# A change to a kernel

A Trainium2 kernel in Tile. Each change is traced through the code before it is run; then its result is given, and at the end why.

## The kernel

This version passes the check below. Parts that the changes do not touch are left out, as marked.

~~~python
import math
from contextlib import ExitStack
import numpy as np
import concourse.bacc as bacc
import concourse.bass as bass
import concourse.bass_utils as bass_utils
import concourse.tile as tile
from concourse import mybir
from concourse._compat import with_exitstack
from concourse.masks import make_identity
F32 = mybir.dt.float32
BF16 = mybir.dt.bfloat16
I32 = mybir.dt.int32
U32 = mybir.dt.uint32
AF = mybir.ActivationFunctionType
OP = mybir.AluOpType
AX = mybir.AxisListType
PSUM = bass.MemoryType.PSUM
DRAM = bass.MemoryType.DRAM
# ... lines 20 to 25 stand in the diff
KD = D // P
CH = 17
G = CH * P
TB = 4
TG = 7
TL = 5
# ... lines 32 to 36 left out
def network(ctx: ExitStack, tc: tile.TileContext, a, out, n_nodes: int, n_edges: int):
    nc = tc.nc
    NT = a["x"].shape[0] // NP
    NE, _, F = a["L0_ffn_W1"].shape
    KF = F // P
    J = n_edges // G
    MAXI = NT * (J + 1)
    IW = -(-MAXI // 512) * 512
    NG = -(-NT // TG)
    blocks = [(t, min(TB, NT - t)) for t in range(0, NT, TB)]
    const = ctx.enter_context(tc.tile_pool(name="const", bufs=1))
    dram = ctx.enter_context(tc.tile_pool(name="dram", bufs=1, space=DRAM))
    held = ctx.enter_context(tc.tile_pool(name="held", bufs=1))
    identf = const.tile([P, P], F32, name="identf")
# ... lines 51 to 54 left out
    nc.gpsimd.iota(iota_i, pattern=[[1, P]], base=0, channel_multiplier=0)
    iota = const.tile([P, P], F32, name="iota")
# ... lines 57 to 60 left out
    nc.gpsimd.iota(base_i, pattern=[[NP, NT]], base=0, channel_multiplier=0)
    tile_base = const.tile([P, NT], F32, name="tile_base")
    nc.vector.tensor_copy(tile_base, base_i)
    ones = const.tile([P, P], F32, name="ones")
    nc.vector.memset(ones, 1.0)
    eps = const.tile([P, 1], F32, name="eps")
    nc.vector.memset(eps, EPS)
    pidx = const.tile([P, 1], F32, name="pidx")
    diag = const.tile([P, P], F32, name="diag")
    nc.vector.scalar_tensor_tensor(
        diag, identf, 1.0, iota, op0=OP.mult, op1=OP.mult, accum_out=pidx
# ... lines 72 to 76 left out
    blank = held.tile([P, D + 2], F32, name="blank")
# ... lines 78 to 92 left out
    def row_to_all(pool, ap, name):
        n = 1
        for s in ap.shape:
            n *= s
        t = pool.tile([P, n], F32, name=name)
        nc.sync.dma_start(t, bass.AP(tensor=ap.tensor, offset=ap.offset, ap=[[0, P], [1, n]]))
        return t
    def edge_ranges():
        CW = -(-n_edges // P)
        with tc.tile_pool(name="rng", bufs=1) as pool, tc.tile_pool(
            name="rng_ps", bufs=2, space=PSUM
        ) as ps:
# ... lines 105 to 118 left out
            col = pool.tile([NT, 16], F32, name="col")
            c = lambda i: col[:, i : i + 1]
            def to_col(i, lhsT, rhs):
                p = ps.tile([P, 512], F32, name="p")
                nc.tensor.matmul(p[:NT, :1], lhsT, rhs, start=True, stop=True)
                nc.vector.tensor_copy(c(i), p[:NT, :1])
                return c(i)
            after = pool.tile([P, P], F32, name="after")
            nc.vector.memset(after, 0.0)
            nc.vector.tensor_copy(after[:, 0 : P - 1], identf[:, 1:P])
            upto = pool.tile([P, P], F32, name="upto")
# ... lines 130 to 211 left out
            it = pool.tile([NT, IW], F32, name="it")
            nc.vector.tensor_copy(it, ii)
            for w in range(0, IW, 512):
                step = pool.tile([NT, 512], F32, name="step", bufs=2)
# ... lines 216 to 228 left out
                to = pool.tile([1, 512], I32, name="to", bufs=2)
# ... lines 230 to 238 left out
        with tc.tile_pool(name="lst", bufs=2) as pool, tc.tile_pool(
            name="lst_ps", bufs=2, space=PSUM
        ) as ps:
# ... lines 242 to 268 left out
                pt = ps.tile([P, 4, P], F32, name="pt")
# ... lines 270 to 291 left out
    def normalize(pool, outs, ins, keep=None):
        n, p = len(ins), ins[0].shape[0]
        mv = keep if keep is not None else pool.tile([P, TB, 2], F32, name="mv")
        for j, x in enumerate(ins):
            st = pool.tile([P, 6], F32, name="st", bufs=4)
            nc.vector.bn_stats(st[:p], x)
            nc.vector.bn_aggr(mv[:p, j, :], st[:p])
        nc.scalar.activation(mv[:p, :n, 1:2], mv[:p, :n, 1:2], AF.Sqrt, bias=eps[:p])
        nc.vector.reciprocal(mv[:p, :n, 1:2], mv[:p, :n, 1:2])
        for j, (o, x) in enumerate(zip(outs, ins)):
            nc.vector.tensor_scalar(
                o, x, mv[:p, j, 0:1], mv[:p, j, 1:2], op0=OP.subtract, op1=OP.mult
            )
    def transpose_to(xT, ps, ins, func=AF.Copy):
        n, q = len(ins), ins[0].shape[0]
        for k in range(KD):
            pt = ps.tile([P, TB, P], F32, name="pt")
            for j, x in enumerate(ins):
                nc.tensor.transpose(pt[:, j, :q], x[:, k * P : (k + 1) * P], identf[:q, :q])
            nc.scalar.activation(
                xT[:, k, : n * q].rearrange("p (j q) -> p j q", q=q), pt[:, :n, :q], func
            )
# ... lines 314 to 323 left out
                    pr = pool.tile([P, D], F32, name="pr", bufs=2)
# ... lines 325 to 329 left out
    def cur_pools(st):
        return dict(
# ... lines 332 to 337 left out
            acc=st.enter_context(tc.tile_pool(name="e_acc", bufs=1, space=PSUM)),
# ... lines 339 to 355 left out
        for h, (lo, hi) in enumerate(parts):
# ... lines 357 to 376 left out
        own = pl["m"].tile([P, CH, P], F32, name="own")
# ... lines 378 to 512 left out
    def gat_edges(H, table, er, er_d, acc, after):
        d = D // H
        w = gat_width(H)
        HW = CH + 2
        HR = H * HW - 2
# ... lines 518 to 520 left out
        with ExitStack() as st:
            one = st.enter_context(tc.tile_pool(name="one", bufs=1))
            zp = st.enter_context(tc.tile_pool(name="z", bufs=4))
            big = st.enter_context(tc.tile_pool(name="big", bufs=2))
            sml = st.enter_context(tc.tile_pool(name="sml", bufs=3))
            ps = st.enter_context(tc.tile_pool(name="ps", bufs=2, space=PSUM))
# ... lines 527 to 564 left out
                s["pq"] = pq = ps.tile([P, 512], F32, name="pq")
                nc.scalar.copy(pq[:, X : X + CH], dl_all[:, t * CH : (t + 1) * CH])
                nc.scalar.copy(pq[:NP, X + CH : X + CH + 1], pidx[:NP])
                own = big.tile([NP, CH * P], BF16, name="own")
# ... lines 569 to 594 left out
            def cast(t):
                S[t]["wt"] = wt = big.tile([P, CH, NP], F32, name="wt")
                if H > 1:
                    nc.scalar.copy(wt, S[t]["oh"])
            def scores(t):
                s = S[t]
                el, er3 = slots[t % SLOTS], s["er3"]
                nc.scalar.copy(
                    el.rearrange("p (h c) -> p c h", h=H)[:, 1 : 1 + CH, :], s["z"][:, :, w : w + H]
                )
                pt = s["pq"][:HR, 0 : 3 * P]
                for i in range(3):
# ... lines 607 to 620 stand in the diff
                nc.vector.tensor_sub(v[:, 0], v[:, 0], v[:, 1])
                s["ex"] = ex = sml.tile([HR, P], F32, name="ex")
                nc.scalar.activation(ex, v[:, 0], AF.Exp)
            def back(t):
                s = S[t]
                nc.tensor.transpose(s["pq"][:, L : L + HR], s["ex"], identf[:HR, :HR])
            def scale(t):
                s = S[t]
                z, wt, pq = s["z"], s["wt"], s["pq"]
# ... lines 630 to 643 left out
            def add_up(t, c0, c1):
                if t < 0:
                    return
                s = S[t]
                if c0 == 0:
                    s["pacc"] = ps.tile([P, 512], F32, name="pacc", bufs=1)
                for c in range(c0, c1):
                    nc.tensor.matmul(
                        s["pacc"][:NP, 0:w], s["wt"][:, c, :], s["z"][:, c, 0:w],
                        start=(c == 0), stop=(c == CH - 1),
                    )
            def end(t):
                s = S[t]
                nc.vector.scalar_tensor_tensor(
                    s["old"], s["pacc"][:NP, 0:w], keep[:NP, t : t + 1], s["old"],
                    op0=OP.mult, op1=OP.add,
# ... lines 660 to 666 stand in the diff
                    S[t]["z"] = fetch(zp, table, w + H, t)
                    prefetch(t)
                far(0)
                near(0)
                far(1)
                for t in range(NT + 2):
                    here = t < NT
                    p = t - 1 if t <= NT else -1
                    if t + 3 < NT:
                        prefetch(t + 3)
                    if here:
# ... lines 678 to 692 stand in the diff
                        far(t + 2)
                    if t + 3 < NT:
                        S[t + 3]["z"] = fetch(zp, table, w + H, t + 3)
                    if 0 <= t - 2:
                        S[t - 2].clear()
    def mean_edges(table, acc, after):
        w = D + 1
        with ExitStack() as st:
            zp = st.enter_context(tc.tile_pool(name="z", bufs=3))
            big = st.enter_context(tc.tile_pool(name="big", bufs=2))
            sml = st.enter_context(tc.tile_pool(name="sml", bufs=3))
            ps = st.enter_context(tc.tile_pool(name="ps", bufs=2, space=PSUM))
# ... lines 705 to 748 left out
    src_all = lists.tile([P, NT * CH], I32, name="src_all")
    dl_all = lists.tile([P, NT * CH], F32, name="dl_all")
    w_all = lists.tile([P, NT * CH], F32, name="w_all")
    m_all = lists.tile([P, NT, 2], F32, name="m_all")
    table1 = dram.tile([NT * NP, gat_width(2) + 2], F32, name="table1")
    table2 = dram.tile([NT * NP, gat_width(1) + 1], F32, name="table2")
# ... lines 755 to 762 stand in the diff
    sums2 = dram.tile([(NT + TL) * NP + P - NP, gat_width(1)], F32, name="sums2")
    sums3 = dram.tile([(NT + TL) * NP + P - NP, D + 1], F32, name="sums3")
    with tc.tile_pool(name="g1w", bufs=1) as wpool, tc.tile_pool(name="g1", bufs=2) as work, tc.tile_pool(
        name="g1p", bufs=2, space=PSUM
    ) as ps:
# ... lines 768 to 770 left out
        for t0, n in blocks:
            xb = work.tile([NP, TB, D], F32, name="xb", bufs=3)
            nc.scalar.dma_start(xb[:, :n, :], x_in[:, t0 : t0 + n, :])
            normalize(work, [xb[:, j, :] for j in range(n)], [xb[:, j, :] for j in range(n)])
            xT = work.tile([P, KD, TB * NP], F32, name="xT")
            transpose_to(xT, ps, [xb[:, j, :] for j in range(n)])
            rows = work.tile([NP, TB, D + 4], F32, name="rows")
# ... lines 778 to 780 left out
                pz = ps.tile([P, 512], F32, name="pz")
# ... lines 782 to 791 left out
            nc.scalar.dma_start(
                table1[t0 * NP : (t0 + n) * NP, :].rearrange("(j p) w -> p j w", p=NP), rows[:, :n, :]
            )
        none = wpool.tile([NT, 2 * P], BF16, name="none")
        nc.vector.memset(none, 0.0)
        for v, k in ((er1_d, 6), (er2_d, 3)):
            nc.sync.dma_start(
                v[:, :, CH:, :].rearrange("t k c e -> t k (c e)"),
                none.unsqueeze(1).to_broadcast([NT, k, 2 * P]),
            )
        for v in (sums1, sums2, sums3):
            nc.sync.dma_start(
                v[NT * NP : (NT + TL) * NP, :].rearrange("(j p) w -> p j w", p=NP),
                blank[:NP, 0 : v.shape[1]].unsqueeze(1).to_broadcast([NP, TL, v.shape[1]]),
            )
            nc.sync.dma_start(v[(NT + TL) * NP :, :], blank[: P - NP, 0 : v.shape[1]])
    gat_general(2, table1, er1, sums1, m_all)
    with tc.tile_pool(name="g2w", bufs=1) as wpool:
        wl = gat_weights(wpool, a["L0_gnn_W2"], a["L0_gnn_al2"], a["L0_gnn_ar2"], 1)
        b1 = row_to_all(wpool, a["L0_gnn_b1"], "b1")
# ... lines 812 to 814 left out
        def after1(t, sums, sml, ps):
            d = D // 2
            v = sums.rearrange("p (h f) -> p h f", h=2)
            rs = sml.tile([NP, 2], F32, name="rs")
# ... lines 819 to 826 left out
            hT = sml.tile([P, KD, NP], F32, name="hT")
            def turn():
                pz = ps.tile([P, 512], F32, name="pz")
                pt = pz[:, 0 : KD * NP].rearrange("p (k q) -> p k q", k=KD)
                for k in range(KD):
                    nc.tensor.transpose(pt[:, k, :], hb[:, k * P : (k + 1) * P], identf[:NP, :NP])
                nc.scalar.activation(hT, pt, AF.Relu)
            def table_rows():
                pz = ps.tile([P, 512], F32, name="pz")
# ... lines 836 to 839 left out
                r = out_rows[t // TL % 2]
                nc.scalar.copy(r[:, t % TL, 1:], pz[:NP, 0 : D + 2])
                if t % TL == TL - 1:
                    t0 = t + 1 - TL
                    to = table2[t0 * NP : (t + 1) * NP, :].rearrange("(j p) w -> p j w", p=NP)
# ... lines 845 to 1093 stand in the diff
    colsum = tail.tile([P, KD, NT], F32, name="colsum")
    with tc.tile_pool(name="f2w", bufs=1) as wpool:
        w1 = wpool.tile([P, KD, D], F32, name="w1")
        w2 = wpool.tile([P, KD, D], F32, name="w2")
        nc.sync.dma_start(w1, a["L1_gnn_W1"].rearrange("(k p) f -> p k f", p=P))
        nc.sync.dma_start(w2, a["L1_gnn_W2"].rearrange("(k p) f -> p k f", p=P))
        b1r = wpool.tile([KD, P], F32, name="b1r")
        nc.sync.dma_start(b1r, a["L1_gnn_b1"].rearrange("(k p) -> k p", p=P))
        b1 = wpool.tile([P, KD], F32, name="b1")
        with tc.tile_pool(name="f2p", bufs=1, space=PSUM) as ps:
            pt = ps.tile([P, P], F32, name="pt")
            nc.tensor.transpose(pt[:, :KD], b1r, identf[:KD, :KD])
            nc.vector.tensor_copy(b1, pt[:, :KD])
        b2 = wpool.tile([1, D], F32, name="b2")
        nc.sync.dma_start(b2, a["L1_gnn_b2"].rearrange("(o d) -> o d", o=1))
        gamma = row_to_all(wpool, a["L1_gnn_gamma"], "gamma")
# ... lines 1110 to 1117 stand in the diff
            def network(sums):
                rs = sml.tile([NP, 1], F32, name="rs")
                nc.vector.tensor_scalar(rs, sums[:, D : D + 1], 1e-6, None, op0=OP.max)
                nc.vector.reciprocal(rs, rs)
                ag = sml.tile([NP, D], F32, name="ag")
                nc.scalar.activation(ag, sums[:, 0:D], AF.Copy, scale=rs)
                pt = ps.tile([P, KD, P], F32, name="pt", bufs=1)
# ... lines 1125 to 1128 left out
                ph = ps.tile([P, KD, P], F32, name="ph", bufs=1)
                hT = sml.tile([P, KD, NP], F32, name="hT")
# ... lines 1131 to 1137 left out
                py = ps.tile([P, 512], F32, name="py", bufs=1)
                nc.tensor.matmul(py[:NP, :D], ones[0:1, :NP], b2, start=True, stop=False)
                for f in range(KD):
                    nc.tensor.matmul(
                        py[:NP, :D], hT[:, f, :], w2[:, f, :], start=False, stop=(f == KD - 1)
                    )
                yb = sml.tile([NP, D], F32, name="yb")
                nc.vector.tensor_add(yb, x4[:, 0:D], py[:NP, :D])
# ... lines 1146 to 1153 stand in the diff
                nc.sync.dma_start(x6_d[rows, :], x6)
            def turn():
                pt = ps.tile([P, KD, P], F32, name="pt", bufs=1)
                for k in range(KD):
                    nc.tensor.transpose(pt[:, k, :NP], x6[:, k * P : (k + 1) * P], identf[:NP, :NP])
                nc.scalar.copy(x6T[:, :, rows], pt[:, :, :NP])
                real = min((t + 1) * NP, n_nodes)
                nc.vector.tensor_reduce(colsum[:, :, t : t + 1], x6T[:, :, t * NP : real], AX.X, OP.add)
# ... lines 1162 to 1164 left out
    with tc.tile_pool(name="f3w", bufs=1) as wpool, tc.tile_pool(name="f3", bufs=2) as work, tc.tile_pool(
        name="f3p", bufs=2, space=PSUM
    ) as ps, tc.tile_pool(name="f3h", bufs=3, space=PSUM) as ps_h:
# ... lines 1168 to 1172 left out
        beta = row_to_all(wpool, a["L1_ffn_beta"], "beta")
# ... lines 1174 to 1176 left out
        py = ps.tile([P, 512], F32, name="py")
# ... lines 1178 to 1192 left out
        nc.vector.tensor_scalar(load, lg, float(n_nodes), None, op0=OP.mult)
# ... lines 1194 to 1202 left out
        top = wpool.tile([1, 8], F32, name="top")
        nc.vector.max(top, lg)
        at = wpool.tile([1, 8], U32, name="at")
        nc.vector.max_index(at, top, lg)
        gate = wpool.tile([1, 2], F32, name="gate")
        nc.vector.tensor_copy(gate, top[:, 0:2])
        softmax(gate, 2, "sm3")
        py = ps.tile([P, 512], F32, name="py")
# ... lines 1211 to 1213 left out
        w1 = wpool.tile([P, 2, KD, F], F32, name="w1")
        w2 = wpool.tile([P, 2, KF, D], F32, name="w2")
        b1 = wpool.tile([P, 2 * KF], F32, name="b1")
        b2 = wpool.tile([1, 2, D], F32, name="b2")
# ... lines 1218 to 1227 left out
            pt = ps.tile([P, 512], F32, name="py")
# ... lines 1229 to 1236 left out
            hT = work.tile([P, 2 * KF, TB * P], F32, name="hT")
            for s in range(2):
                for f in range(KF):
                    ph = ps_h.tile([P, TB * P], F32, name="ph")
# ... lines 1241 to 1247 left out
            yb = work.tile([P, TB, D], F32, name="yb")
# ... lines 1249 to 1254 left out
                py = ps.tile([P, 512], F32, name="py")
# ... lines 1256 to 1275 left out
    src, dst = np.asarray(inputs["src"]), np.asarray(inputs["dst"])
    w = np.asarray(inputs["edge_weight"])
    n, e = x.shape[0], src.shape[0]
    rows = -(-n // NP) * NP
# ... lines 1280 to 1296 left out
~~~

## The check

Each version is built for the chip and then run in the instruction-level simulator with its race detector on. The run must end, and the outputs must be finite and agree with the reference within bounds. A version can fail by a data race, a semaphore race, a deadlock, NaN or inf, wrong values, a read of memory that it has not written, or a refusal by the build. The simulator fills memory that was never written with NaN and refuses most reads of bytes that still belong to an earlier tile. Tile gives a tile its slot at its first write; tiles of one tag take their slots in the order in which the code first writes them, while other ready work may be reordered; a deadlock over slots is found when the kernel is built. The race detector takes semaphore waits and drains, with what follows from them, as order. Queue order serves between TensorE's matmuls and transposes, except in the row-tile case below; on another engine it does not order a compute instruction's write after an earlier compute instruction's read, whatever the distance. It also counts as data races, when nothing orders them, two engines on one PSUM bank and 32-partition quadrant, reads included; two matmuls from different row tiles of one tiling mode into one bank and quadrant; and two Pool instructions in which different Q7 cores both read or both write the same 16 partitions, the cores being counted from each operand's start partition. A wait on an engine's compute instruction covers its earlier compute instructions. Most reads of SBUF or PSUM bytes last written under another tensor's name are refused, padding included.

## Change 1, to the kernel above

~~~diff
--- before.py
+++ after.py
@@ -20,6 +20,7 @@
 SP = mybir.EngineType.SP
 DVE = mybir.EngineType.DVE
 PE = mybir.EngineType.PE
+ACT = mybir.EngineType.Activation
 P = 128
 NP = 125
 D = 256
@@ -607,14 +608,14 @@
                     nc.tensor.transpose(pt[:, i * P : (i + 1) * P], el[:, i : i + HR], identf)
                 E = sml.tile([HR, P], F32, name="E")
                 nc.vector.tensor_reduce(E, er3.rearrange("r i e -> r e i"), AX.X, OP.add)
-                f = sml.tile([HR, 3 * P], F32, name="f")
+                f = sml.tile([HR, 3 * P], F32, name="f", bufs=2)
                 nc.vector.tensor_tensor_scan(f, s["mask"][:, 0 : 3 * P], pt, -BIG, op0=OP.add, op1=OP.max)
-                g = sml.tile([HR, 2 * P], F32, name="g")
+                g = sml.tile([HR, 2 * P], F32, name="g", bufs=2)
                 nc.vector.tensor_tensor_scan(
                     g[:, ::-1], s["mask"][:, 3 * P : P : -1], f[:, 3 * P - 1 : P - 1 : -1], -BIG,
                     op0=OP.add, op1=OP.max,
                 )
-                v = sml.tile([HR, 2, P], F32, name="v")
+                v = sml.tile([HR, 2, P], F32, name="v", bufs=2)
                 nc.vector.tensor_add(v[:, 0], pt[:, P : 2 * P], E)
                 nc.vector.tensor_add(v[:, 1], g[:, 0:P], E)
                 nc.vector.scalar_tensor_tensor(v, v, SLOPE, v, op0=OP.mult, op1=OP.max)
@@ -660,7 +661,7 @@
                 )
                 s["after"] = after(t, s["old"], sml, ps)
             def step(t, i):
-                if 0 <= t < NT:
+                if 0 <= t < NT and S[t]["after"][i]:
                     S[t]["after"][i]()
             with tc.manual_schedule():
                 for t in range(3):
@@ -678,15 +679,20 @@
                         cast(t)
                         scores(t)
                     step(t - 2, 0)
-                    add_up(p, 0, 9)
+                    add_up(p, 0, 4)
+                    step(t - 2, 1)
+                    add_up(p, 4, 8)
                     if here:
                         back(t)
-                    step(t - 2, 1)
-                    add_up(p, 9, CH)
+                    step(t - 2, 2)
+                    add_up(p, 8, 12)
                     if t + 1 < NT:
                         near(t + 1)
+                    step(t - 2, 3)
+                    add_up(p, 12, CH)
                     if here:
                         scale(t)
+                    step(t - 2, 4)
                     if 0 <= p:
                         end(p)
                     if t + 2 < NT:
@@ -755,8 +761,7 @@
     table3 = dram.tile([NT * NP, D + 1], F32, name="table3")
     er1_d = dram.tile([NT, 6, CH + 2, P], BF16, name="er1_d")
     er2_d = dram.tile([NT, 3, CH + 2, P], BF16, name="er2_d")
-    x2_d = dram.tile([NT * NP, D], F32, name="x2_d")
-    x3_d = dram.tile([NT * NP, D], F32, name="x3_d")
+    x2_d = dram.tile([NT * NP + P - NP, D], F32, name="x2_d")
     x5_d = dram.tile([NT * NP, D], F32, name="x5_d")
     x6_d = dram.tile([NT * NP, D], F32, name="x6_d")
     sums1 = dram.tile([(NT + TL) * NP + P - NP, gat_width(2)], F32, name="sums1")
@@ -799,6 +804,7 @@
                 v[:, :, CH:, :].rearrange("t k c e -> t k (c e)"),
                 none.unsqueeze(1).to_broadcast([NT, k, 2 * P]),
             )
+        nc.sync.dma_start(x2_d[NT * NP :, :], blank[: P - NP, 0:D])
         for v in (sums1, sums2, sums3):
             nc.sync.dma_start(
                 v[NT * NP : (NT + TL) * NP, :].rearrange("(j p) w -> p j w", p=NP),
@@ -845,249 +851,300 @@
                     for q in (slice(0, 112), slice(112, NP)):
                         nc.sync.dma_start(to[q], r[q, :, 0 : D + 2])
                     nc.scalar.copy(er2[:NP, t0 : t + 1, :], r[:, :, D + 2 :])
-            return turn, table_rows
+            return turn, None, table_rows, None, None
         gat_edges(2, table1, er1, er1_d, sums1, after1)
     gat_general(1, table2, er2, sums2, m_all)
-    with tc.tile_pool(name="g3w", bufs=1) as wpool:
+    N = NT * NP
+    EC = -(-N // P) + 1
+    NC = 512
+    MB = 2 * N // P + NE
+    assert NE * EC + NE <= NC and MB <= P
+    xn_d = dram.tile([N, D], F32, name="xn_d")
+    y_d = dram.tile([2 * N + NC * P, D], F32, name="y_d")
+    mix = tc.alloc_tile_pool(name="mix", bufs=1, side="right")
+    nc.sync.dma_start(y_d[2 * N : 2 * N + P - NP, :], blank[: P - NP, 0:D])
+    free = mix.tile([P, NE], F32, name="free")
+    nc.vector.tensor_scalar(free, iota[:, :NE], float(EC * P), None, op0=OP.mult)
+    with tc.tile_pool(name="g3w", bufs=1) as wpool, tc.tile_pool(name="g3p", bufs=1, space=PSUM) as ps_l:
         gb2 = row_to_all(wpool, a["L0_gnn_b2"], "gb2")
-        xbs = []
+        wg = wpool.tile([P, KD, NE], F32, name="wg")
+        nc.sync.dma_start(wg, a["L0_ffn_Wg"].rearrange("(k p) e -> p k e", p=P))
+        bg = wpool.tile([1, NE], F32, name="bg")
+        nc.sync.dma_start(bg, a["L0_ffn_bg"].rearrange("(o e) -> o e", o=1))
+        less = wpool.tile([P, P], F32, name="less")
+        nc.vector.tensor_scalar(less, iota, pidx, None, op0=OP.is_gt)
+        col_i = wpool.tile([P, NE * EC], I32, name="col_i")
+        nc.gpsimd.iota(col_i, pattern=[[P, NE * EC]], base=0, channel_multiplier=0)
+        col_f = wpool.tile([P, NE * EC], F32, name="col_f")
+        nc.vector.tensor_copy(col_f, col_i)
+        node_i = wpool.tile([P, 2, NT], I32, name="node_i")
+        nc.gpsimd.iota(node_i, pattern=[[N, 2], [NP, NT]], base=1, channel_multiplier=1)
+        node = wpool.tile([P, 2, NT], F32, name="node")
+        nc.vector.tensor_copy(node, node_i)
+        listed = ps_l.tile([P, 512], F32, name="listed")
+        batch = {}
         def after2(t, sums, sml, ps):
             if t % TL == 0:
                 xb = sml.tile([NP, TL, D], F32, name="xb", bufs=2)
                 nc.sync.dma_start(xb, x_in[:, t : t + TL, :])
                 nc.vector.tensor_add(xb, xb, gb2[:NP].unsqueeze(1).to_broadcast([NP, TL, D]))
-                xbs.append(xb)
-            xs = xbs[t // TL]
-            xb = xs[:, t % TL, :]
+                batch[t // TL] = xb, sml.tile([NP, TL, D], F32, name="xn", bufs=2)
+            xs, xns = batch[t // TL]
+            x2, xn = xs[:, t % TL, :], xns[:, t % TL, :]
             rs = sml.tile([NP, 1], F32, name="rs")
             nc.vector.tensor_scalar(rs, sums[:, 0:1], 1e-30, None, op0=OP.max)
             nc.vector.reciprocal(rs, rs)
+            xT = sml.tile([P, KD, NP], F32, name="xT", bufs=2)
+            pick = sml.tile([NP, 3, NE], F32, name="pick", bufs=2)
+            low = sml.tile([NP, 2, P], F32, name="low", bufs=2)
+            high = sml.tile([NP, 2, NE * EC], F32, name="high", bufs=1)
+            pz = []
             def add():
-                nc.vector.scalar_tensor_tensor(xb, sums[:, 1:], rs, xb, op0=OP.mult, op1=OP.add)
+                nc.vector.scalar_tensor_tensor(x2, sums[:, 1:], rs, x2, op0=OP.mult, op1=OP.add)
+                st = sml.tile([NP, 6], F32, name="st", bufs=2)
+                mv = sml.tile([NP, 2], F32, name="mv", bufs=2)
+                nc.vector.bn_stats(st, x2)
+                nc.vector.bn_aggr(mv, st)
+                nc.scalar.activation(mv[:, 1:2], mv[:, 1:2], AF.Sqrt, bias=eps[:NP])
+                nc.vector.reciprocal(mv[:, 1:2], mv[:, 1:2])
+                nc.vector.tensor_scalar(xn, x2, mv[:, 0:1], mv[:, 1:2], op0=OP.subtract, op1=OP.mult)
                 if t % TL == TL - 1:
-                    to = x2_d[(t + 1 - TL) * NP : (t + 1) * NP, :].rearrange("(j p) d -> p j d", p=NP)
-                    for q in (slice(0, 112), slice(112, NP)):
-                        nc.sync.dma_start(to[q], xs[q])
-            return add, lambda: None
+                    rows = slice((t + 1 - TL) * NP, (t + 1) * NP)
+                    for to, v in ((x2_d, xs), (xn_d, xns)):
+                        to = to[rows, :].rearrange("(j p) d -> p j d", p=NP)
+                        for q in (slice(0, 112), slice(112, NP)):
+                            nc.sync.dma_start(to[q], v[q])
+            def turn():
+                pz.append(ps.tile([P, 512], F32, name="pz", bufs=1))
+                pt = pz[0][:, 0 : KD * NP].rearrange("p (k q) -> p k q", k=KD)
+                for k in range(KD):
+                    nc.tensor.transpose(pt[:, k, :], xn[:, k * P : (k + 1) * P], identf[:NP, :NP])
+                nc.scalar.copy(xT, pt)
+            def gate():
+                pg = pz[0][:NP, 256 : 256 + NE]
+                for k in range(KD):
+                    nc.tensor.matmul(pg, xT[:, k, :], wg[:, k, :], start=(k == 0), stop=False)
+                nc.tensor.matmul(pg, ones[0:1, :NP], bg, start=False, stop=True)
+                gs = sml.tile([NP, NE], F32, name="gs", bufs=2)
+                nc.scalar.copy(gs, pg)
+                top = sml.tile([NP, 8], F32, name="top", bufs=2)
+                nc.vector.max(top, gs)
+                at = sml.tile([NP, 8], U32, name="at", bufs=2)
+                nc.vector.max_index(at, top, gs)
+                e2 = sml.tile([NP, 2], F32, name="e2", bufs=2)
+                nc.vector.tensor_copy(e2, at[:, 0:2])
+                nc.vector.tensor_tensor(
+                    pick[:, 0:2, :], iota[:NP, :NE].unsqueeze(1).to_broadcast([NP, 2, NE]),
+                    e2.unsqueeze(2).to_broadcast([NP, 2, NE]), OP.is_equal,
+                )
+                nc.vector.tensor_add(pick[:, 2, :], pick[:, 0, :], pick[:, 1, :])
+            def rank():
+                pr = pz[0][:, 272 : 272 + 2 * NE]
+                nc.tensor.matmul(pr[:NP, 0:NE], less[:NP, :NP], pick[:, 2, :], start=True, stop=True)
+                nc.tensor.matmul(pr[:, NE:], ones[:NP, :], pick[:, 2, :], start=True, stop=True)
+                at_row = sml.tile([NP, NE], F32, name="at_row", bufs=2)
+                nc.vector.tensor_add(at_row, free[:NP], pr[:NP, 0:NE])
+                pos = sml.tile([NP, 2], F32, name="pos", bufs=2)
+                for s in range(2):
+                    nc.vector.scalar_tensor_tensor(
+                        pick[:, s, :], pick[:, s, :], 1.0, at_row, op0=OP.mult, op1=OP.mult,
+                        accum_out=pos[:, s : s + 1],
+                    )
+                nc.vector.tensor_add(free, free, pr[:, NE:])
+                within = sml.tile([NP, 2], I32, name="within", bufs=2)
+                nc.vector.tensor_copy(within, pos)
+                nc.vector.tensor_single_scalar(within, within, P - 1, OP.bitwise_and)
+                nc.vector.tensor_sub(pos, pos, within)
+                nc.vector.tensor_tensor(
+                    low, iota[:NP].unsqueeze(1).to_broadcast([NP, 2, P]),
+                    within.unsqueeze(2).to_broadcast([NP, 2, P]), OP.is_equal,
+                )
+                for s in range(2):
+                    nc.vector.tensor_scalar(
+                        high[:, s, :], col_f[:NP], pos[:, s : s + 1], node[:NP, s, t : t + 1],
+                        op0=OP.is_equal, op1=OP.mult,
+                    )
+            def enter():
+                for s in range(2):
+                    nc.tensor.matmul(
+                        listed[:, 0 : NE * EC], low[:, s, :], high[:, s, :],
+                        start=(t + s == 0), stop=(t + s == NT),
+                    )
+            return add, turn, gate, rank, enter
         gat_edges(1, table2, er2, er2_d, sums2, after2)
-    CAP = NT * NP + P
-    MB = 2 * NT * NP // P + NE
-    xs_d = dram.tile([NE * CAP + NE * P, D], F32, name="xs_d")
-    ys_d = dram.tile([MB * P, D], F32, name="ys_d")
-    place = held.tile([NP, NT, 2], I32, name="place")
-    expert = held.tile([NP, NT, 2], F32, name="expert")
-    result = held.tile([NP, NT, 2], I32, name="result")
-    blk_e = held.tile([1, P], I32, name="blk_e")
-    blk_row = held.tile([1, P], I32, name="blk_row")
-    def unordered(inst, group):
-        tc.declare_no_dep(inst.ins, group=group, reason="they write different rows")
-        tc.add_to_no_dep_group(group, inst.ins)
-    with tc.tile_pool(name="f1w", bufs=1) as wpool:
+        found = mix.tile([P, NC], F32, name="found")
+        nc.vector.memset(found[:, NE * EC :], 0.0)
+        nc.vector.tensor_copy(found[:, 0 : NE * EC], listed[:, 0 : NE * EC])
+    with tc.tile_pool(name="f1w", bufs=1) as wpool, tc.tile_pool(name="f1x", bufs=3) as work, tc.tile_pool(
+        name="f1p", bufs=2, space=PSUM
+    ) as ps:
         w1 = wpool.tile([P, NE, KD, F], F32, name="w1")
         w2 = wpool.tile([P, NE, KF, D], F32, name="w2")
         for e in range(NE):
             nc.sync.dma_start(w1[:, e], a["L0_ffn_W1"][e].rearrange("(k p) f -> p k f", p=P))
-            nc.sync.dma_start(w2[:, e], a["L0_ffn_W2"][e].rearrange("(k p) f -> p k f", p=P))
-        with tc.tile_pool(name="f1a", bufs=1) as cpool, tc.tile_pool(name="f1", bufs=2) as work, tc.tile_pool(
-            name="f1p", bufs=2, space=PSUM
-        ) as ps:
-            wg = cpool.tile([P, KD, NE], F32, name="wg")
-            nc.sync.dma_start(wg, a["L0_ffn_Wg"].rearrange("(k p) e -> p k e", p=P))
-            bg = cpool.tile([1, NE], F32, name="bg")
-            nc.sync.dma_start(bg, a["L0_ffn_bg"].rearrange("(o e) -> o e", o=1))
-            less = cpool.tile([P, P], F32, name="less")
-            nc.vector.tensor_scalar(less, iota, pidx, None, op0=OP.is_gt)
-            upto = cpool.tile([P, P], F32, name="upto")
-            nc.vector.tensor_scalar(upto, iota, pidx, None, op0=OP.is_ge)
-            after = cpool.tile([P, P], F32, name="after")
-            nc.vector.memset(after, 0.0)
-            nc.vector.tensor_copy(after[:, 0 : P - 1], identf[:, 1:P])
-            free = cpool.tile([P, NE], F32, name="free")
-            nc.vector.tensor_scalar(free, iota[:, :NE], float(CAP), None, op0=OP.mult)
-            zero = cpool.tile([P, D], F32, name="zero")
-            nc.vector.memset(zero, 0.0)
-            for e in range(NE):
-                i = nc.sync.dma_start(xs_d[NE * CAP + e * P : NE * CAP + (e + 1) * P, :], zero)
-                unordered(i, "xs")
-            for t0, n in blocks:
-                xn = work.tile([NP, TB, D], F32, name="xn", bufs=3)
-                nc.sync.dma_start(
-                    xn[:, :n, :], x2_d[t0 * NP : (t0 + n) * NP, :].rearrange("(j p) d -> p j d", p=NP)
-                )
-                xs = [xn[:, j, :] for j in range(n)]
-                normalize(work, xs, xs)
-                xT = work.tile([P, KD, TB * NP], F32, name="xT")
-                transpose_to(xT, ps, [xn[:, j, :] for j in range(n)])
-                for j in range(n):
-                    pg = ps.tile([P, 512], F32, name="py")
-                    for k in range(KD):
-                        nc.tensor.matmul(
-                            pg[:NP, :NE], xT[:, k, j * NP : (j + 1) * NP], wg[:, k, :], start=(k == 0), stop=False
-                        )
-                    nc.tensor.matmul(pg[:NP, :NE], ones[0:1, :NP], bg, start=False, stop=True)
-                    gs = work.tile([NP, NE], F32, name="gs")
-                    nc.vector.tensor_copy(gs, pg[:NP, :NE])
-                    top = work.tile([NP, 8], F32, name="top")
-                    nc.vector.max(top, gs)
-                    at = work.tile([NP, 8], U32, name="at")
-                    nc.vector.max_index(at, top, gs)
-                    nc.vector.tensor_copy(expert[:, t0 + j, :], at[:, 0:2])
-                    pick = work.tile([NP, 3, NE], F32, name="pick")
-                    for s in range(2):
-                        nc.vector.tensor_scalar(
-                            pick[:, s, :], iota[:NP, :NE], expert[:, t0 + j, s : s + 1], None, op0=OP.is_equal
-                        )
-                    nc.vector.tensor_add(pick[:, 2, :], pick[:, 0, :], pick[:, 1, :])
-                    pr = ps.tile([P, 2, NE], F32, name="pr")
-                    nc.tensor.matmul(pr[:NP, 0, :], less[:NP, :NP], pick[:, 2, :], start=True, stop=True)
-                    nc.tensor.matmul(pr[:, 1, :], ones[:NP, :], pick[:, 2, :], start=True, stop=True)
-                    at_row = work.tile([NP, NE], F32, name="at_row")
-                    nc.vector.tensor_add(at_row, free[:NP], pr[:NP, 0, :])
-                    pos = work.tile([NP, 2], F32, name="pos")
-                    for s in range(2):
-                        nc.vector.scalar_tensor_tensor(
-                            pick[:, s, :], pick[:, s, :], 1.0, at_row, op0=OP.mult, op1=OP.mult,
-                            accum_out=pos[:, s : s + 1],
-                        )
-                    nc.vector.tensor_copy(place[:, t0 + j, :], pos)
-                    nc.vector.tensor_add(free, free, pr[:, 1, :])
-                    for s in range(2):
-                        i = nc.gpsimd.indirect_dma_start(
-                            out=xs_d[:, :],
-                            out_offset=bass.IndirectOffsetOnAxis(ap=place[:, t0 + j, s : s + 1], axis=0),
-                            in_=xn[:, j, :], in_offset=None,
-                        )
-                        unordered(i, "xs")
-            fi = cpool.tile([1, NE], I32, name="fi")
-            nc.vector.tensor_copy(fi, free[0:1, :])
-            for e in range(NE):
-                r = nc.values_load(fi[0:1, e : e + 1], engines=[SP], min_val=0, max_val=NE * CAP,
-                                   skip_runtime_bounds_check_because="it counts rows")
-                i = nc.sync.dma_start(xs_d[bass.ds(r, P), :], zero)
-                unordered(i, "xs")
-            col = cpool.tile([NE, 8], F32, name="col")
-            c = lambda i: col[:, i : i + 1]
-            def to_col(i, lhsT, rhs):
-                p = ps.tile([P, 512], F32, name="py")
-                nc.tensor.matmul(p[:NE, :1], lhsT, rhs, start=True, stop=True)
-                nc.vector.tensor_copy(c(i), p[:NE, :1])
-                return c(i)
-            to_col(0, free, identf[:, 0:1])
-            nc.vector.tensor_scalar(c(1), pidx[:NE], float(CAP), None, op0=OP.mult)
-            nc.vector.tensor_sub(c(0), c(0), c(1))
-            JB = -(-NT * NP // P)
-            jr_i = cpool.tile([NE, JB], I32, name="jr_i")
-            nc.gpsimd.iota(jr_i, pattern=[[P, JB]], base=0, channel_multiplier=0)
-            jr = cpool.tile([NE, JB], F32, name="jr")
-            nc.vector.tensor_copy(jr, jr_i)
-            nc.vector.tensor_scalar(
-                jr, jr, c(0), None, op0=OP.is_lt, op1=OP.add, accum_out=c(2)
-            )
-            to_col(3, upto[:NE, :NE], c(2))
-            nc.vector.tensor_sub(c(4), c(3), c(2))
-            nc.vector.scalar_tensor_tensor(c(4), c(4), -float(P), c(1), op0=OP.mult, op1=OP.add)
+            nc.scalar.dma_start(w2[:, e], a["L0_ffn_W2"][e].rearrange("(k p) f -> p k f", p=P))
+        b1r = wpool.tile([NE * KF, P], F32, name="b1r")
+        nc.sync.dma_start(b1r, a["L0_ffn_b1"].rearrange("e (k p) -> (e k) p", p=P))
+        b2 = row_to_all(wpool, a["L0_ffn_b2"], "b2").rearrange("p (e f) -> p e f", e=NE)
+        pt = ps.tile([P, 512], F32, name="py")
+        nc.tensor.transpose(pt[:, : NE * KF], b1r, identf[: NE * KF, : NE * KF])
+        b1 = wpool.tile([P, NE, KF], F32, name="b1")
+        nc.scalar.copy(b1.rearrange("p e k -> p (e k)"), pt[:, : NE * KF])
+        own_i = wpool.tile([P, NC], I32, name="own_i")
+        nc.gpsimd.iota(own_i, pattern=[[P, NC]], base=2 * N + 1, channel_multiplier=1)
+        own = wpool.tile([P, NC], F32, name="own")
+        nc.vector.tensor_copy(own, own_i)
+        lone = wpool.tile([P, NC], F32, name="lone")
+        nc.vector.tensor_scalar(lone, found, 0.5, None, op0=OP.is_lt)
+        rows = wpool.tile([P, NC, 2], I32, name="rows")
+        nc.vector.tensor_mul(own, own, lone)
+        nc.vector.scalar_tensor_tensor(rows[:, :, 1], found, -1.0, own, op0=OP.add, op1=OP.add)
+        nc.vector.tensor_scalar(lone, found, N + 0.5, float(N), op0=OP.is_gt, op1=OP.mult)
+        nc.vector.tensor_sub(found, found, lone)
+        nc.vector.tensor_scalar(rows[:, :, 0], found, -1.0, 0.0, op0=OP.add, op1=OP.max)
+        upto = wpool.tile([P, P], F32, name="upto")
+        nc.vector.tensor_scalar(upto, iota, pidx, None, op0=OP.is_ge)
+        after = wpool.tile([P, P], F32, name="after")
+        nc.vector.memset(after, 0.0)
+        nc.vector.tensor_copy(after[:, 0 : P - 1], identf[:, 1:P])
+        col = wpool.tile([NE, 8], F32, name="col")
+        c = lambda i: col[:, i : i + 1]
+        def to_col(i, lhsT, rhs):
             p = ps.tile([P, 512], F32, name="py")
-            nc.tensor.matmul(
-                p[:, :NE], c(4).to_broadcast([NE, P]), identf[:NE, :NE], start=True, stop=True
-            )
-            back = cpool.tile([P, NE], F32, name="back")
-            nc.vector.tensor_copy(back, p[:, :NE])
-            yrow = cpool.tile([NP, NT, 2], F32, name="yrow")
-            nc.vector.tensor_copy(yrow, place)
-            less_e = cpool.tile([NP, NT, 2], F32, name="less_e")
-            for e in range(NE):
-                nc.vector.tensor_scalar(
-                    less_e, expert, float(e), back[:NP, e : e + 1], op0=OP.is_equal, op1=OP.mult
-                )
-                nc.vector.tensor_sub(yrow, yrow, less_e)
-            nc.vector.tensor_copy(result, yrow)
-            to_col(5, after[:NE, :NE], c(4))
-            nc.vector.tensor_scalar(
-                c(6), c(3), -float(P), float(NE * CAP), op0=OP.mult, op1=OP.add
-            )
-            nc.vector.scalar_tensor_tensor(
-                c(5), c(6), identf[:NE, NE - 1 : NE], c(5), op0=OP.mult, op1=OP.add
-            )
-            nc.vector.tensor_sub(c(5), c(5), c(4))
-            step = cpool.tile([NE, P], F32, name="step")
-            nc.vector.tensor_scalar(step, iota[:NE, :], c(3), None, op0=OP.is_ge)
-            p = ps.tile([P, 512], F32, name="py")
-            nc.tensor.matmul(p[:1, :P], ones[:NE, 0:1], step, start=True, stop=True)
-            nc.vector.tensor_scalar(blk_e, p[:1, :P], float(NE - 1), None, op0=OP.min)
-            p = ps.tile([P, 512], F32, name="py")
-            nc.tensor.matmul(p[:1, :P], c(5), step, start=True, stop=True)
-            rf = cpool.tile([1, P], F32, name="rf")
-            nc.vector.scalar_tensor_tensor(
-                rf, iota[0:1, :], float(P), p[:1, :P], op0=OP.mult, op1=OP.add
-            )
-            nc.vector.tensor_copy(blk_row, rf)
-        with tc.tile_pool(name="f1b", bufs=1) as cpool, tc.tile_pool(name="f1x", bufs=3) as work, tc.tile_pool(
-            name="f1bp", bufs=2, space=PSUM
-        ) as ps:
-            b1 = row_to_all(cpool, a["L0_ffn_b1"], "b1").rearrange("p (e f) -> p e f", e=NE)
-            b2 = row_to_all(cpool, a["L0_ffn_b2"], "b2").rearrange("p (e f) -> p e f", e=NE)
-            for b in range(MB):
-                r = nc.values_load(blk_row[0:1, b : b + 1], engines=[SP], min_val=0, max_val=NE * (CAP + P) - P,
-                                   skip_runtime_bounds_check_because="it counts rows")
-                e = nc.values_load(blk_e[0:1, b : b + 1], engines=[PE, DVE], min_val=0, max_val=NE - 1,
-                                   skip_runtime_bounds_check_because="it is clamped")
-                one = bass.ds(e, 1)
-                xs = work.tile([P, D], F32, name="xs", bufs=6)
-                nc.sync.dma_start(xs, xs_d[bass.ds(r, P), :])
-                pt = ps.tile([P, KD, P], F32, name="pt")
-                for k in range(KD):
-                    nc.tensor.transpose(pt[:, k, :], xs[:, k * P : (k + 1) * P], identf)
-                xT = work.tile([P, KD, P], F32, name="xT")
-                nc.vector.tensor_copy(xT, pt)
-                ph = ps.tile([P, F], F32, name="ph")
+            nc.tensor.matmul(p[:NE, :1], lhsT, rhs, start=True, stop=True)
+            nc.vector.tensor_copy(c(i), p[:NE, :1])
+            return c(i)
+        to_col(0, free, identf[:, 0:1])
+        nc.vector.tensor_scalar(c(1), pidx[:NE], float(EC * P), None, op0=OP.mult)
+        nc.vector.tensor_sub(c(0), c(0), c(1))
+        jr_i = wpool.tile([NE, EC], I32, name="jr_i")
+        nc.gpsimd.iota(jr_i, pattern=[[P, EC]], base=0, channel_multiplier=0)
+        jr = wpool.tile([NE, EC], F32, name="jr")
+        nc.vector.tensor_copy(jr, jr_i)
+        nc.vector.tensor_scalar(
+            jr, jr, c(0), None, op0=OP.is_lt, op1=OP.add, accum_out=c(2)
+        )
+        to_col(3, upto[:NE, :NE], c(2))
+        nc.vector.tensor_scalar(c(1), pidx[:NE], float(EC), None, op0=OP.mult)
+        nc.vector.tensor_sub(c(4), c(2), c(3))
+        nc.vector.tensor_add(c(4), c(4), c(1))
+        to_col(5, after[:NE, :NE], c(4))
+        nc.vector.tensor_scalar(c(6), c(3), -1.0, float(NE * EC), op0=OP.mult, op1=OP.add)
+        nc.vector.scalar_tensor_tensor(
+            c(5), c(6), identf[:NE, NE - 1 : NE], c(5), op0=OP.mult, op1=OP.add
+        )
+        nc.vector.tensor_sub(c(5), c(5), c(4))
+        step = wpool.tile([NE, P], F32, name="step")
+        nc.vector.tensor_scalar(step, iota[:NE, :], c(3), None, op0=OP.is_ge)
+        p = ps.tile([P, 512], F32, name="py")
+        nc.tensor.matmul(p[:1, :P], ones[:NE, 0:1], step, start=True, stop=True)
+        blk_e = wpool.tile([1, P], I32, name="blk_e")
+        nc.vector.tensor_scalar(blk_e, p[:1, :P], float(NE - 1), None, op0=OP.min)
+        p = ps.tile([P, 512], F32, name="py")
+        nc.tensor.matmul(p[:1, :P], c(5), step, start=True, stop=True)
+        blk_c = wpool.tile([1, P], I32, name="blk_c")
+        nc.vector.tensor_add(blk_c, iota[0:1, :], p[:1, :P])
+        V = [dict() for _ in range(MB)]
+        def collect(b):
+            if b >= MB:
+                return
+            v = V[b]
+            at = nc.values_load(blk_c[0:1, b : b + 1], engines=[DVE], min_val=0, max_val=NC - 1,
+                                skip_runtime_bounds_check_because="it counts columns")
+            v["rows"] = r = work.tile([P, 2], I32, name="r", bufs=8)
+            nc.vector.tensor_copy(r, rows[:, bass.ds(at, 1), :].rearrange("p o k -> p (o k)"))
+            v["x"] = x = work.tile([P, D], F32, name="x", bufs=6)
+            nc.gpsimd.indirect_dma_start(
+                out=x, out_offset=None, in_=xn_d[:, :],
+                in_offset=bass.IndirectOffsetOnAxis(ap=r[:, 0:1], axis=0),
+            )
+        def turn(b):
+            if b >= MB:
+                return
+            v = V[b]
+            pt = ps.tile([P, KD, P], F32, name="pt")
+            for k in range(KD):
+                nc.tensor.transpose(pt[:, k, :], v["x"][:, k * P : (k + 1) * P], identf)
+            v["xT"] = xT = work.tile([P, KD, P], F32, name="xT")
+            nc.vector.tensor_copy(xT, pt)
+            e = nc.values_load(blk_e[0:1, b : b + 1], engines=[PE, ACT, DVE], min_val=0, max_val=NE - 1,
+                               skip_runtime_bounds_check_because="it is clamped")
+            v["one"] = one = bass.ds(e, 1)
+            v["w"] = w = work.tile([P, KD, F], F32, name="w")
+            nc.vector.tensor_copy(w, w1[:, one].rearrange("p o k f -> p (o k) f"))
+        def first(b):
+            v = V[b]
+            one = v["one"]
+            ph = ps.tile([P, KF, P], F32, name="ph")
+            v["hT"] = hT = work.tile([P, KF, P], F32, name="hT")
+            for f in range(KF):
                 for k in range(KD):
                     nc.tensor.matmul(
-                        ph, xT[:, k, :], w1[:, one, k, :].rearrange("p o f -> p (o f)"),
-                        start=(k == 0), stop=(k == KD - 1),
+                        ph[:, f, :], v["w"][:, k, f * P : (f + 1) * P],
+                        v["xT"][:, k, :], start=(k == 0), stop=(k == KD - 1),
                     )
-                h = work.tile([P, F], F32, name="h")
-                nc.vector.tensor_add(h, ph, b1[:, one, :].rearrange("p o f -> p (o f)"))
-                nc.scalar.activation(h, h, AF.Gelu)
-                pq = ps.tile([P, KF, P], F32, name="pq")
-                for f in range(KF):
-                    nc.tensor.transpose(pq[:, f, :], h[:, f * P : (f + 1) * P], identf)
-                hT = work.tile([P, KF, P], F32, name="hT")
-                nc.scalar.copy(hT, pq)
-                py = ps.tile([P, 512], F32, name="py")
-                for f in range(KF):
-                    nc.tensor.matmul(
-                        py[:, :D], hT[:, f, :], w2[:, one, f, :].rearrange("p o f -> p (o f)"),
-                        start=(f == 0), stop=(f == KF - 1),
-                    )
-                y = work.tile([P, D], F32, name="y", bufs=4)
-                nc.vector.tensor_add(y, py[:, :D], b2[:, one, :].rearrange("p o f -> p (o f)"))
-                nc.sync.dma_start(ys_d[b * P : (b + 1) * P, :], y)
+                nc.scalar.activation(
+                    hT[:, f, :], ph[:, f, :], AF.Gelu, bias=b1[:, one, f : f + 1].rearrange("p o f -> p (o f)")
+                )
+        def second(b):
+            if b < 0:
+                return
+            v = V[b]
+            py = ps.tile([P, 512], F32, name="py")
+            for f in range(KF):
+                nc.tensor.matmul(
+                    py[:, :D], v["hT"][:, f, :], w2[:, v["one"], f, :].rearrange("p o f -> p (o f)"),
+                    start=(f == 0), stop=(f == KF - 1),
+                )
+            y = work.tile([P, D], F32, name="y", bufs=4)
+            nc.vector.tensor_add(y, py[:, :D], b2[:, v["one"], :].rearrange("p o f -> p (o f)"))
+            i = nc.gpsimd.indirect_dma_start(
+                out=y_d[:, :], out_offset=bass.IndirectOffsetOnAxis(ap=v["rows"][:, 1:2], axis=0),
+                in_=y, in_offset=None,
+            )
+            tc.declare_no_dep(i.ins, group="y", reason="they write different rows")
+            tc.add_to_no_dep_group("y", i.ins)
+            v.clear()
+        for b in range(4):
+            collect(b)
+        turn(0)
+        for b in range(MB + 1):
+            collect(b + 4)
+            turn(b + 1)
+            if b < MB:
+                first(b)
+            second(b - 1)
+    mix.release()
+    mv3 = held.tile([NP, NT, 2], F32, name="mv3")
     with tc.tile_pool(name="f1c", bufs=2) as work:
-        for t0, n in blocks:
-            yg = work.tile([NP, TB, 2, D], F32, name="yg", bufs=3)
-            for j in range(n):
-                for s in range(2):
-                    nc.gpsimd.indirect_dma_start(
-                        out=yg[:, j, s, :], out_offset=None, in_=ys_d[:, :],
-                        in_offset=bass.IndirectOffsetOnAxis(ap=result[:, t0 + j, s : s + 1], axis=0),
-                    )
-            x2 = work.tile([NP, TB, D], F32, name="x2", bufs=3)
-            nc.sync.dma_start(
-                x2[:, :n, :], x2_d[t0 * NP : (t0 + n) * NP, :].rearrange("(j p) d -> p j d", p=NP)
-            )
-            x3 = [yg[:, j, 0, :] for j in range(n)]
-            for j in range(n):
-                nc.vector.tensor_add(x3[j], yg[:, j, 0, :], yg[:, j, 1, :])
-                nc.vector.tensor_add(x3[j], x3[j], x2[:, j, :])
-            nc.sync.dma_start(
-                x3_d[t0 * NP : (t0 + n) * NP, :].rearrange("(j p) w -> p j w", p=NP), yg[:, :n, 0, :]
-            )
-            rows = work.tile([NP, TB, D + 1], F32, name="rows")
+        for t0 in range(0, NT, TL):
+            lo, hi = t0 * NP, (t0 + TL) * NP
+            v = []
+            for name, src, r0 in (("x2", x2_d, lo), ("ya", y_d, lo), ("yb", y_d, N + lo)):
+                v.append(work.tile([P, TL, D], F32, name=name, bufs=3))
+                nc.sync.dma_start(
+                    v[-1], bass.AP(tensor=src.tensor, offset=src.offset + r0 * D, ap=[[D, P], [NP * D, TL], [1, D]])
+                )
+            x3, ya, yb = (t[:NP] for t in v)
+            nc.vector.tensor_add(x3, x3, ya)
+            nc.vector.tensor_add(x3, x3, yb)
+            rows = work.tile([NP, TL, D + 1], F32, name="rows")
             nc.vector.memset(rows[:, :, D : D + 1], 1.0)
-            normalize(work, [rows[:, j, 0:D] for j in range(n)], x3)
-            nc.sync.dma_start(
-                table3[t0 * NP : (t0 + n) * NP, :].rearrange("(j p) w -> p j w", p=NP), rows[:, :n, :]
-            )
+            mv = mv3[:, t0 : t0 + TL, :]
+            st = work.tile([NP, TL, 6], F32, name="st")
+            for j in range(TL):
+                nc.vector.bn_stats(st[:, j, :], x3[:, j, :])
+                nc.vector.bn_aggr(mv[:, j, :], st[:, j, :])
+            rstd = work.tile([NP, TL, 1], F32, name="rstd")
+            nc.scalar.activation(mv[:, :, 1:2], mv[:, :, 1:2], AF.Sqrt, bias=eps[:NP])
+            nc.vector.reciprocal(rstd, mv[:, :, 1:2])
+            for j in range(TL):
+                nc.vector.tensor_scalar(
+                    rows[:, j, 0:D], x3[:, j, :], mv[:, j, 0:1], rstd[:, j, :], op0=OP.subtract, op1=OP.mult
+                )
+            to = table3[lo:hi, :].rearrange("(j p) w -> p j w", p=NP)
+            for q in (slice(0, 112), slice(112, NP)):
+                nc.sync.dma_start(to[q], rows[q])
     mean_general(table3, sums3)
     tail = ctx.enter_context(tc.tile_pool(name="tail", bufs=1))
     x6T = tail.tile([P, KD, NT * NP], F32, name="x6T")
@@ -1110,8 +1167,6 @@
         beta = row_to_all(wpool, a["L1_gnn_beta"], "beta")
         def after3(t, sml, ps):
             rows = slice(t * NP, (t + 1) * NP)
-            x3 = sml.tile([NP, D], F32, name="x3")
-            nc.sync.dma_start(x3, x3_d[rows, :])
             x4 = sml.tile([NP, D + 1], F32, name="x4")
             nc.sync.dma_start(x4, table3[rows, :])
             x6 = sml.tile([NP, D], F32, name="x6")
@@ -1146,8 +1201,10 @@
                 mv = sml.tile([NP, 1, 2], F32, name="mv1")
                 normalize(sml, [yb], [yb], keep=mv)
                 nc.vector.tensor_mul(yb, yb, gamma[:NP])
-                nc.vector.tensor_add(yb, yb, beta[:NP])
-                nc.vector.tensor_add(yb, yb, x3)
+                nc.vector.scalar_tensor_tensor(yb, yb, mv3[:, t, 0:1], beta[:NP], op0=OP.add, op1=OP.add)
+                nc.vector.scalar_tensor_tensor(
+                    yb, x4[:, 0:D], mv3[:, t, 1:2], yb, op0=OP.mult, op1=OP.add
+                )
                 nc.sync.dma_start(x5_d[rows, :], yb)
                 mv = sml.tile([NP, 1, 2], F32, name="mv2")
                 normalize(sml, [x6], [yb], keep=mv)
~~~

### Trace

1. Hunks, in order.
 - `ACT` becomes an engine name.
 - In `scores`, tags `f`, `g` and `v` drop from the pool's 3 slots to 2.
 - `step` skips None. The loop splits `add_up` into 0-4, 4-8, 8-12, 12-17 and calls five steps.
 - `x2_d` gains 3 rows, filled from `blank`; `x3_d` goes.
 - `after1` returns five entries.
 - `after2` now normalizes, gates, ranks and lists nodes into PSUM tile `listed`. New DRAM tiles are `xn_d` and `y_d`; new pool `mix` is on the right side.
 - The expert phase gathers rows by indirect DMA, runs blocks in a software pipeline and scatters to `y_d`.
 - The combine phase works by TL tiles, keeps `mv3` in `held`, and `after3` rebuilds x3 from `x4`.

2. Slots of `f`, `g`, `v`. All three are written and consumed inside one `scores(t)`; what outlives it is `ex`, which keeps 3 slots. At t=2 slot 0 is reused after scores(0) ended. No cycle.

3. Loop indices. `S[t]["after"]` is set by `end(p)` at trip p+1. At trip t, `step(t - 2, i)` reads an entry set at trip t-1. First use is t=2, last t=NT+1 with tile NT-1. At t=NT+1, p=-1 and `add_up` returns at `if t < 0`. Both after functions return five entries, so index 4 exists. `pacc` covers c=0..16 once, with start at 0 and stop at 16, in its own bank.

4. Does reordering `after1` matter? `turn` is step 0 and `table_rows` step 2; `hT` is written before it is read, as code order has it.

5. `pz` in `after2`: one bank, one slot. Columns 0-249 take transposes, 256.. the gate group, 272.. two rank products. A start flag clears the whole bank's bits on the 32-partition quadrants it writes, as the Trainium skill's PSUM page states, but not data. The gate group finishes before rank starts, and transposes finish before the gate's start. No group is open across another's start. PE writes against ACT and DVE reads of the same bank are dependencies Tile serializes. The next tile's `pz` is first written at its `turn`, after this tile's `rank`.

6. `listed`: start at `t + s == 0` only for t=0,s=0; stop at t=NT-1,s=1. For t=0,s=1 the sum is 1, so it accumulates. It has its own pool `g3p`, so its bank is shared with no other start, and its 0:NE*EC columns are all written. Bank count: `pq` 2, `pacc` 1, `pz` 1, `listed` 1, which equals the H=2 call's 2+1+2 among visible tags.

7. Slots in `after2`. `xb` of batch 1 is loaded in end(5), trip 6, into the second slot. Batch 2 is loaded in end(10), trip 11, over batch 0, whose last store is issued by step 0 of tile 4 in trip 6. `xn` is first written in `add` for tile 5k, in order. `high` has one slot: written by `rank`, read by `enter`, same trip, before the next `rank`. Engine orders agree with code order, so no wait points backward.

8. Numbers of the listing. `pos` = e*EC*P + rank. `within` = pos & 127, and `pos - within` is a multiple of 128, which `col_f` holds. `node` = 1 + N*s + NP*t + p. Each pair lands at one (within, column), and no two pairs share a place, since `free` grows by the column sums after `at_row` reads it. An expert gets at most N entries, and EC*P > N. Does `accum_out` into `pos` before the later read need more? Tile orders same-engine dependencies.

9. Row tables. For found=0: `own` = 2N+1+128c+p, and adding found-1 gives 2N+128c+p, below 2N+512*128. For found=N+5: slot row N+4, gather row 4. Empty entries gather row 0. `found` columns past NE*EC are zeroed by the memset. Every engine operand is in SBUF at partition 0 with fp32 pointer scalars.

10. Block map. c4[e] = c2-c3+e*EC, so b+c4[e] is the column; c4[0]=0. c5 telescopes to c4[e+1]-c4[e], and the last becomes NE*EC-c3-c4. Surplus blocks get column NE*EC+b-total, at most NE of them since total is at least 2N/128; the assert keeps that below 512. The total never exceeds `MB`, by the ceilings. Do sizes satisfy the assert? NE and N are unseen; `blk_e` had 128 entries with the same MB before, which supports MB only.

11. Pipeline. `collect(b+4)` writes `x` slot of block b-2, read by turn(b-2) earlier. `r` has 8: block b+4 replaces b-4, whose scatter was issued in trip b-3. `xT`, `w`, `hT` have 3 slots; turn(b+1) replaces b-2, already used by first(b-2), and hT(b) replaces b-3, used by second(b-3) in trip b-2. The last trip b=MB runs only second(MB-1). PSUM: `py`, `pt`, `ph` at 2 slots each, six banks if KF*P fits one bank.

12. `first`: each f is a closed group in `ph`; the next start leaves finished data. Output partitions are hidden units, and `b1` after the transpose is [p, e, k], so the bias matches. Is the bias with a register offset legal on ScalarE? `b1[:, one, f : f + 1]` reduces to [P,1] and `e` is loaded on ACT through `engines=[PE, ACT, DVE]`. The ScalarE page allows per-partition pointer biases; the Trainium skill does not say whether that pointer may hold a register offset. This stays a residual risk.

13. DRAM order. Scatters to `y_d` drop mutual dependencies only; their rows are unique (step 9), surplus rows included. The blank write and the later reads are outside the group, so they stay ordered. Gathers from `xn_d` depend on its stores. Rows 0..2N-1 of `y_d` are each written by a visited block.

14. Combine reads. The access starts at r0 with 128 partitions and 5 steps of 125 rows, up to hi+2. For the last trip of `x2_d` that is row N+2, in its N+3 rows and blank-filled. For `yb` it is 2N+2, covered by the blank write to `y_d[2N:2N+3]`. What `blank` holds is left out, but only `t[:NP]` is used after. Row 0 of partition 124 at j=4 is hi-1, correct.

15. `mv3`: column 1 becomes sqrt(var+eps); `rstd` is separate. So x4*std + mean restores x3, and `after3` adds beta and the rest with [NP,1] pointers. `x4` is loaded in the same function. No printed line still uses `x3_d`.

16. Space. `after2` grows by `xn` at 2 x 5 KiB plus `low` 2 KiB and `high`; 3.5 KiB returns from `f`, `g`, `v`. The rest of the pools is left out, so no total can be formed. H=1 carries smaller tables than H=2.

17. Weighing: no printed line produces a fault. The riskiest new access is the 128-partition read running three rows past the node range, closed by the blank writes to `x2_d` and `y_d`. Open doubts are SBUF space and the register-offset bias, both build refusals. The forecast is a pass.

Verdict before the run: it passes the check (chance of passing: 77 in 100).

### Result

The version passed the check.

## Why change 1 passed

A near version produced NaN or inf:

~~~text
NonfiniteError: x2_d_119 has 768 nan elements, 0.46875%
~~~

From that version to this one:

~~~diff
--- before.py
+++ after.py
@@ -805,4 +805,5 @@
                 none.unsqueeze(1).to_broadcast([NT, k, 2 * P]),
             )
+        nc.sync.dma_start(x2_d[NT * NP :, :], blank[: P - NP, 0:D])
         for v in (sums1, sums2, sums3):
             nc.sync.dma_start(
@@ -862,4 +863,5 @@
     y_d = dram.tile([2 * N + NC * P, D], F32, name="y_d")
     mix = tc.alloc_tile_pool(name="mix", bufs=1, side="right")
+    nc.sync.dma_start(y_d[2 * N : 2 * N + P - NP, :], blank[: P - NP, 0:D])
     free = mix.tile([P, NE], F32, name="free")
     nc.vector.tensor_scalar(free, iota[:, :NE], float(EC * P), None, op0=OP.mult)
~~~

The combine phase could most easily have broken. Each load takes `ap=[[D, P], [NP * D, TL], [1, D]]`: 128 partitions over tiles of 125 rows. Partitions 125 to 127 at the last tile step reach rows hi to hi+2. On earlier trips those rows are nodes of the next batch. On the last trip they are rows N to N+2 of `x2_d` and 2N to 2N+2 for the `yb` load of `y_d`. No node store covers the first three.

The version stays right because `x2_d` has `P - NP` more rows and two `dma_start` calls from `blank` fill them and the `y_d` rows. Only `t[:NP]` is computed on, but the load itself is checked.

The near version lacks exactly those two fills. Its message fits in count: the access has 128 x 5 x 256 = 163840 elements, three unwritten rows are 768, and 768/163840 is 0.46875%. The tensor named is `x2_d`, the first in the load loop. The `y_d` fill was not tested alone; those rows would likely fail too, because a scatter reaches them only where column 0 has empty places. The deciding rule is the check's: memory never written holds NaN. The code gives the rows.

On a chip. No chip run of this version is shown, and a pass in the simulator leaves that open.

The trace in hindsight. The forecast was right, by the right cause: step 14 followed the read to row N+2 and named the fills, and step 17 ranked it as the riskiest access.

Two side remarks are false. Step 9: "with fp32 pointer scalars": the row-table lines use immediates such as `0.5`, `-1.0` and `N + 0.5`. Step 16: "grows by `xn` at 2 x 5 KiB plus `low` 2 KiB and `high`" leaves out `xT`, two slots of 2 x 125 x 4 = 1000 bytes, and small tiles such as `pick`.

The pass settles both open doubts for the build: space suffices, and the ScalarE bias with a register offset is accepted. Steps 10, 14 and 16 rested partly on left-out sizes and on the contents of `blank`.

To carry over. When a load is widened from 125 to 128 partitions over 125-row tiles, compute its last row on the last trip and find the write that fills the extra rows, even if no later instruction uses them.
